# A change to a kernel

A Trainium2 kernel in raw Bass. Each change is traced through the code before it is run; then its result is given, and at the end why.

## The inputs

From the reference program:

~~~python
kernel_name = 'mk_adj_resnorm_d2_adj_r2_43e054'
_drawn_inputs = setup_inputs
def setup_inputs(seed: int=0):
    np.random.seed(seed)
    _w = jnp.asarray
    def _rec_inputs():
        import jax
        import jax.numpy as jnp
        _gk = jax.random.key(seed)
        x = -9.806e-05 + 1 * jax.random.normal(jax.random.fold_in(_gk, 1), (4096, 64), jnp.float32)
        _w = (1.0 + jnp.arange(4096, dtype=jnp.float32)) ** (-0.5)
        _w = _w / _w.mean()
        _pij = jnp.clip(0.00195312 * _w[:, None] * _w[None, :], 0.0, 1.0)
        _a = jax.random.uniform(jax.random.fold_in(_gk, 2), (4096, 4096)) < _pij
        adj = _a.astype(jnp.int32)
        return (x, adj)
    x, adj = _rec_inputs()
    def _L0_gnn_setup():
        import jax, jax.numpy as jnp
        import numpy as np
        ALPHA = 0.2
        NEG_BIG = -9000000000000000.0
        key = jax.random.key(seed)
        k1, k2, k3, k4, k5 = jax.random.split(key, 5)
        N, M, F_in, F_out = (4096, 4096, 64, 64)
        item_embs = jax.random.normal(k1, (N, F_in), dtype=jnp.float32)
        entity_embs = jax.random.normal(k2, (M, F_in), dtype=jnp.float32)
        adj = jax.random.randint(k3, (N, M), 0, 2, dtype=jnp.int32)
        W = jax.random.normal(k4, (F_in, F_out), dtype=jnp.float32)
        a = jax.random.normal(k5, (2 * F_out, 1), dtype=jnp.float32)
        return {'item_embs': item_embs, 'entity_embs': entity_embs, 'adj': adj, 'W': W, 'a': a}
    _L0_gnn_all = _L0_gnn_setup()
    _L0_gnn_in = {k: v for k, v in _L0_gnn_all.items() if k in ('entity_embs', 'W', 'a')}
    del _L0_gnn_all
    def _L1_gnn_setup():
        import jax, jax.numpy as jnp
        import numpy as np
        N = 4096
        F_IN = 64
        F_OUT = 64
        ALPHA = 0.2
        NEG_INF = -9000000000000000.0
        key = jax.random.key(seed)
        k1, k2, k3, k4 = jax.random.split(key, 4)
        h = jax.random.normal(k1, (N, F_IN), dtype=jnp.float32)
        adj = jax.random.randint(k2, (N, N), 0, 2, dtype=jnp.int32)
        W = jax.random.normal(k3, (F_OUT, F_IN), dtype=jnp.float32) * (1.0 / np.sqrt(F_IN))
        a = jax.random.normal(k4, (2 * F_OUT,), dtype=jnp.float32) * (1.0 / np.sqrt(2 * F_OUT))
        return {'h': h, 'adj': adj, 'W': W, 'a': a}
    _L1_gnn_all = _L1_gnn_setup()
    _L1_gnn_in = {k: v for k, v in _L1_gnn_all.items() if k in ('W', 'a')}
    del _L1_gnn_all
    return {'x': x, 'adj': adj, 'L0_gnn_entity_embs': _L0_gnn_in['entity_embs'], 'L0_gnn_W': _L0_gnn_in['W'], 'L0_gnn_a': _L0_gnn_in['a'], 'L1_gnn_W': _L1_gnn_in['W'], 'L1_gnn_a': _L1_gnn_in['a']}
def setup_inputs(seed=0):
    import zlib
    import numpy as np
    out = dict(_drawn_inputs(seed))
    spreads = {}
    factors = {}
    for name, (base, spread) in spreads.items():
        noise = np.random.default_rng([zlib.crc32(name.encode()), seed]).standard_normal(out[name].shape)
        drawn = base * np.exp(spread * noise) if base else spread * noise
        out[name] = jnp.asarray(drawn.astype(out[name].dtype))
    for name, factor in factors.items():
        out[name] = (out[name] * factor).astype(out[name].dtype)
    return out
~~~

## The kernel

This version passes the check below. Parts that the changes do not touch are left out, as marked.

~~~python
from contextlib import ExitStack
import concourse.bass as bass
from concourse import mybir
ALU = mybir.AluOpType
ACT = mybir.ActivationFunctionType
AX = mybir.AxisListType
F32 = mybir.dt.float32
BF16 = mybir.dt.bfloat16
I32 = mybir.dt.int32
U8 = mybir.dt.uint8
P = 128
SLOPE = 0.2
EPS = 1e-5
SHRINK = 2.0 ** -40
BIG = 2.0 ** 60
def two_attention_layers(nc, x, adj, e, eT, xT, w0T, a0, w1, w1T, a1, out):
    N, F = x.shape
    T = N // P
    GT = 8
    G = T // GT
    GW = GT * P
    H = N // 2
    BANK = 512
    VW = F + 1
    SIX = 6
    LEAD = GT // 2 * SIX
    with ExitStack() as ctx:
        def sb(name, shape, dt):
            return ctx.enter_context(nc.sbuf_tensor(name, shape, dt))
        def sem(name):
            return ctx.enter_context(nc.semaphore(name))
        absent = sb("absent", [P, 2 * GT, N], BF16)
        edges = sb("edges", [P, 2, H], I32)
# ... lines 34 to 41 stand in the diff
        attended = sb("attended", [P, GT, VW], F32)
        tmp = sb("tmp", [P, 2, GT, F], F32)
        tmp_a, tmp_b = tmp[:, 0, :, :], tmp[:, 1, :, :]
        acc_sb = tmp[0:VW, :, :, :].rearrange("p a k f -> p (a k f)")
        ident = sb("ident", [P, P], F32)
        ident_b = sb("ident_b", [P, P], BF16)
        minus_big = sb("minus_big", [P, P], BF16)
# ... lines 49 to 60 stand in the diff
        u_parts = sb("u_parts", [P, GT, 3], BF16)
# ... lines 62 to 74 stand in the diff
        eT_sb = absent[0:F, GT:GT + 2, :].rearrange("p a b -> p (a b)").bitcast(F32)
        xT_sb = absent[0:F, GT + 2:GT + 4, :].rearrange("p a b -> p (a b)").bitcast(F32)
        weights_in = sem("weights_in")
        nodes_in = sem("nodes_in")
        columns_in = sem("columns_in")
        chunk_in = [sem("chunk_in0"), sem("chunk_in1")]
        chunk_masked = sem("chunk_masked")
        consts_made = sem("consts_made")
        ones_made = sem("ones_made")
# ... lines 84 to 93 stand in the diff
        row_low = sem("row_low")
        lowest_made = sem("lowest_made")
        pool_step = sem("pool_step")
# ... lines 97 to 99 left out
        spread_kept = sem("spread_kept")
# ... lines 101 to 103 left out
        scored = sem("scored")
        exped = sem("exped")
        used = sem("used")
        acc_kept = sem("acc_kept")
        acc_turned = sem("acc_turned")
        attended_made = sem("attended_made")
        den_made = sem("den_made")
        neg_made = sem("neg_made")
        neg_exped = sem("neg_exped")
# ... lines 113 to 118 stand in the diff
        block = ctx.enter_context(nc.Block())
        def by_tile(a):
# ... lines 121 to 131 stand in the diff
                        sp.wait_ge(chunk_masked, 2 * T * layer + 2 * t + half - 1)
                    sp.dma_start(edges[:, half, :],
# ... lines 134 to 149 stand in the diff
            steps = [0]
            def mine(ins):
                steps[0] += 1
                ins.then_inc(pool_step, 1)
                pool.wait_ge(pool_step, steps[0])
            mine(pool.memset(ident[:, :], 0.0))
            mine(pool.affine_select(out=ident[:, :], in_=ident[:, :], compare_op=ALU.not_equal,
                                    fill=1.0, base=0, pattern=[[-1, P]], channel_multiplier=1))
            mine(pool.tensor_copy(ident_b[:, :], ident[:, :]))
            mine(pool.tensor_scalar(minus_big[:, :], ident[:, :], -BIG, None, ALU.mult))
# ... lines 160 to 170 stand in the diff
                    pool.wait_ge(scored, T * (n - 1))
# ... lines 172 to 178 stand in the diff
                cols = slice(g * GT, (g + 1) * GT)
# ... lines 180 to 190 stand in the diff
                mine(pool.tensor_tensor(mz[:, 0, :], mz[:, 5, :], u_parts[:, :, 0], ALU.subtract))
                mine(pool.tensor_copy(u_parts[:, :, 1], mz[:, 0, :]))
                mine(pool.tensor_tensor(mz[:, 1, :], mz[:, 0, :], u_parts[:, :, 1], ALU.subtract))
                pool.tensor_copy(u_parts[:, :, 2], mz[:, 1, :]).then_inc(parts_made, 1)
                pool.wait_ge(parts_made, n + 1)
            def wide(column):
# ... lines 197 to 203 stand in the diff
                pool.wait_ge(sum_kept, layer + 1)
                mine(pool.tensor_tensor(
                    tmp_a[:, :, :], value_sum[:, 0:F].unsqueeze(1).to_broadcast([P, GT, F]),
                    wide(empty[:, n % 2, :]), ALU.mult))
                mine(pool.tensor_tensor(tmp_b[:, :, :], attended[:, :, 0:F], tmp_a[:, :, :], ALU.add))
                pool.wait_ge(den_made, 2 * (n + 1))
                mine(pool.tensor_tensor(tmp_a[:, :, :], tmp_b[:, :, :], wide(dens[:, 1, :]), ALU.mult))
                h, other = tmp_a, tmp_b
                if layer == 0:
                    mine(pool.tensor_tensor(tmp_b[:, :, :], tmp_a[:, :, :], here, ALU.add))
                    h, other = tmp_b, tmp_a
                pool.tensor_scalar(other[:, :, :], h[:, :, :], 0.0, None, ALU.min).then_inc(neg_made, 1)
                mine(pool.tensor_scalar(h[:, :, :], h[:, :, :], 0.0, -1.0, ALU.max, ALU.add))
                pool.wait_ge(neg_exped, n + 1)
                mine(pool.tensor_tensor(h[:, :, :], h[:, :, :], other[:, :, :], ALU.add))
                pool.tensor_tensor(here, here, h[:, :, :], ALU.add).then_inc(y_made, 1)
                pool.wait_ge(mean_made, n + 1)
                mine(pool.tensor_scalar(stats[:, 1, :], stats[:, 0, :], 1.0 / F, None, ALU.mult))
                mine(pool.tensor_tensor(here, here, wide(stats[:, 1, :]), ALU.subtract))
                pool.tensor_tensor(tmp_a[:, :, :], here, here, ALU.mult).then_inc(square_made, 1)
                pool.wait_ge(var_made, n + 1)
                mine(pool.tensor_scalar(stats[:, 3, :], stats[:, 2, :], 1.0 / F, EPS, ALU.mult, ALU.add))
                mine(pool.tensor_tensor(stats[:, 1, :], stats[:, 3, :], half_neg[:, :], ALU.pow))
                pool.tensor_tensor(here, here, wide(stats[:, 1, :]), ALU.mult).then_inc(normed, 1)
            for layer in range(2):
                columns(layer)
                diagonal(layer, 0)
                guard(layer, 0)
                for g in range(G):
                    if g + 1 < G:
                        diagonal(layer, g + 1)
                    if g > 0:
# ... lines 236 to 242 stand in the diff
                act.wait_ge(chunk_in[half], 16 * T * layer + 16 * (t + 1))
# ... lines 244 to 271 stand in the diff
                               ).then_inc(spread_kept, 1)
            def keep_rows(n):
                act.wait_ge(rows_done, n + 1)
                at = 32 * (n % 2)
                nc.scalar.copy(u_rows[at:at + 3, :], misc[0:3, :, :].rearrange("p a b -> p (a b)")
# ... lines 277 to 283 stand in the diff
                    act.wait_ge(normed, n)
                nc.scalar.copy(acc_sb, acc[0:VW, :, :].rearrange("p a b -> p (a b)")
                               ).then_inc(acc_kept, 1)
            def keep_attended(n):
                act.wait_ge(acc_turned, n + 1)
                nc.scalar.copy(attended[:, :, :].rearrange("p (a k) f -> p a (k f)", a=2),
                               misc[:, :, 0:4 * VW]).then_inc(attended_made, 1)
            def exp_neg(layer, g):
                n = layer * G + g
                act.wait_ge(neg_made, n + 1)
                it = tmp_a if layer == 0 else tmp_b
                nc.scalar.activation(it[:, :, :], it[:, :, :], ACT.Exp).then_inc(neg_exped, 1)
            def group(layer, g):
                n = layer * G + g
                nxt = n + 1
                incoming = nxt < 2 * G
# ... lines 300 to 320 stand in the diff
                    for i in range(2):
# ... lines 322 to 335 stand in the diff
                    group(layer, g)
# ... lines 337 to 342 stand in the diff
            dve.memset(pick[:, :, :], 0.0).then_inc(ones_made, 1)
            dve.memset(u_rows[:, :], 0.0).then_inc(ones_made, 1)
            dve.wait_ge(ones_made, 3)
            dve.memset(pick[0:3, 0, :], 1.0).then_inc(ones_made, 1)
            dve.memset(pick[32:35, 1, :], 1.0).then_inc(ones_made, 1)
            dve.wait_ge(weights_in, 16 * 5)
            for layer in range(2):
# ... lines 350 to 384 stand in the diff
                dve.wait_ge(attended_made, n + 1)
                dve.scalar_tensor_tensor(out=dens[:, 0, :], in0=empty[:, n % 2, :], scalar=float(N),
                                         in1=attended[:, :, F], op0=ALU.mult,
                                         op1=ALU.add).then_inc(den_made, 1)
                dve.wait_ge(den_made, 2 * n + 1)
                dve.reciprocal(dens[:, 1, :], dens[:, 0, :]).then_inc(den_made, 1)
            def row_sums(layer, g, second):
# ... lines 392 to 435 stand in the diff
            pe.wait_ge(weights_in, 16 * 5)
            pe.wait_ge(reps_made, 2)
# ... lines 438 to 443 left out
            pe.wait_ge(weights_kept, 1)
            pe.wait_ge(columns_in, 32)
            def node0():
# ... lines 447 to 494 stand in the diff
                                     start=True, stop=True)
                last.then_inc(spread_done, 1)
            def rows(n):
                pe.wait_ge(parts_made, n + 1)
                pe.wait_ge(spread_kept, n + 1)
                for k in range(GT):
                    last = pe.matmul(misc[0:3, k // 4, (k % 4) * P:(k % 4 + 1) * P],
                                     u_parts[:, k, :], ident_b[:, :], start=True, stop=True)
                last.then_inc(rows_done, 1)
                pe.wait_ge(rows_kept, n + 1)
# ... lines 505 to 516 left out
            def use(n, jt, slot, first):
                pe.wait_ge(exped, n * T + jt + 1)
                for b in range(2):
                    last = pe.matmul(acc[0:VW, b, :], values_now[:, slot, :],
                                     probs[:, slot, b * BANK:(b + 1) * BANK],
                                     start=first, stop=False, skip_group_check=True)
                last.then_inc(used, 1)
# ... lines 524 to 537 stand in the diff
                    n = layer * G + g
                    for jt in range(2):
# ... lines 540 to 542 left out
                    if g > 0:
                        pe.wait_ge(acc_kept, n)
# ... lines 545 to 567 stand in the diff
    from concourse import mybir as _mybir
    from concourse.bass_utils import run_bass_kernel_spmd as _run
    nc = _bacc.Bacc("TRN2", target_bir_lowering=False, num_devices=1)
    x, e = _np.asarray(x), _np.asarray(L0_gnn_entity_embs)
    w0, w1 = _np.asarray(L0_gnn_W), _np.asarray(L1_gnn_W)
# ... lines 573 to 587 left out
~~~

## The check

Each version is built for the chip and then run in the instruction-level simulator with its race detector on. The run must end, and the outputs must be finite and agree with the reference within bounds. A version can fail by a data race, a semaphore race, a deadlock, NaN or inf, wrong values, a read of memory that it has not written, or a refusal by the build. The simulator fills memory that was never written with NaN and refuses most reads of bytes that still belong to an earlier tile.

## Change 1, to the kernel above

~~~diff
--- before.py
+++ after.py
@@ -34,8 +34,9 @@
         d_row = sb("d_row", [P, N], F32)
         s_row = sb("s_row", [P, 2, GW], F32)
         probs = sb("probs", [P, 2, GW], F32)
-        nodes = sb("nodes", [P, T, F], F32)
-        values = sb("values", [P, T, VW], F32)
+        nodes = sb("nodes", [P, T, VW], F32)
+        entities = sb("entities", [P, T, VW], F32)
+        values = [entities, nodes]
         values_now = sb("values_now", [P, 2, VW], F32)
         unused = sb("unused", [P, H], U8)
         u_rows = sb("u_rows", [P, GW], BF16)
@@ -49,12 +50,11 @@
         ones = sb("ones", [P, P], F32)
         pick = sb("pick", [P, 2, P], BF16)
         value_sum = sb("value_sum", [P, VW], F32)
-        d_col = sb("d_col", [P, T], F32)
-        nd8_col = sb("nd8_col", [P, T], F32)
-        s_col = sb("s_col", [P, T], F32)
-        s8_col = sb("s8_col", [P, T], F32)
-        s2_col = sb("s2_col", [P, T], F32)
-        low = sb("low", [P, 2, GT], F32)
+        d_col = sb("d_col", [P, 2, T], F32)
+        nd8_col = sb("nd8_col", [P, 2, T], F32)
+        s_col = sb("s_col", [P, 2, T], F32)
+        s8_col = sb("s8_col", [P, 2, T], F32)
+        low = sb("low", [P, 3, GT], F32)
         lowest = sb("lowest", [P, GT], F32)
         empty = sb("empty", [P, 2, GT], F32)
         mz = sb("mz", [P, 6, GT], F32)
@@ -62,13 +62,14 @@
         dens = sb("dens", [P, 2, GT], F32)
         stats = sb("stats", [P, 4, GT], F32)
         half_neg = sb("half_neg", [P, GT], F32)
-        w0T_sb, w1_sb = tmp_b[0:F, 0, :], tmp_b[0:F, 1, :]
+        w0T_sb, w1_sb, w1T_sb = tmp_b[0:F, 0, :], tmp_b[0:F, 1, :], tmp_b[0:F, 3, :]
         a_sb = tmp_b[0:F, 2, 0:4].rearrange("f (l c) -> f l c", l=2)
         a_rep = tmp_a[0:F, 0:4, :].rearrange("f (l h) c -> f l (h c)", l=2)
-        w_rep = sb("w_rep", [F, 2, P], F32)
-        w_src = sb("w_src", [F, 2], F32)
-        into1 = sb("into1", [F, F + 2], F32)
-        turned = probs[0:F, :, 0:BANK]
+        sum_rep = tmp_a[0:VW, 0:2, :].rearrange("f a b -> f (a b)")
+        w_rep = [tmp_b[0:F, 4:6, :].rearrange("f a b -> f (a b)"),
+                 sb("w_rep", [F, P], F32)[:, :]]
+        w_cols = sb("w_cols", [F, 2, 2], F32)
+        turner = sb("turner", [VW, VW], F32)
         work = [ctx.enter_context(nc.psum_tensor(f"work{i}", [P, GW], F32)) for i in range(2)]
         acc = ctx.enter_context(nc.psum_tensor("acc", [P, 2, BANK], F32))
         misc = ctx.enter_context(nc.psum_tensor("misc", [P, 2, BANK], F32))
@@ -84,10 +85,13 @@
         reps_made = sem("reps_made")
         weights_done = sem("weights_done")
         weights_kept = sem("weights_kept")
+        row_turner_made = sem("row_turner_made")
         turned_done = sem("turned_done")
         turned_kept = sem("turned_kept")
         node_done = sem("node_done")
         node_kept = sem("node_kept")
+        sum_col_done = sem("sum_col_done")
+        sum_rep_made = sem("sum_rep_made")
         sum_done = sem("sum_done")
         sum_kept = sem("sum_kept")
         cols_made = sem("cols_made")
@@ -113,6 +117,9 @@
         y_made = sem("y_made")
         mean_made = sem("mean_made")
         square_made = sem("square_made")
+        finish_step = sem("finish_step")
+        spread_var_made = sem("spread_var_made")
+        last_scale_made = sem("last_scale_made")
         var_made = sem("var_made")
         normed = sem("normed")
         stored = sem("stored")
@@ -121,11 +128,10 @@
             return a.rearrange("(t p) f -> p t f", p=P)
         @block.sync
         def _(sp):
-            for to, frm in ((w0T_sb, w0T), (w1_sb, w1), (into1[:, 0:F], w1T),
-                            (a_sb[:, 0, :], a0), (a_sb[:, 1, :], a1)):
+            for to, frm in ((w0T_sb, w0T), (a_sb[:, 0, :], a0), (w1_sb, w1), (a_sb[:, 1, :], a1),
+                            (w1T_sb, w1T)):
                 sp.dma_start(to, frm).then_inc(weights_in, 16)
             sp.dma_start(eT_sb, eT).then_inc(columns_in, 16)
-            sp.dma_start(xT_sb, xT).then_inc(columns_in, 16)
             def load_tile(layer, t, first):
                 for half in range(2):
                     if not first:
@@ -134,16 +140,19 @@
                                  adj[bass.ds(t * P, P), half * H:(half + 1) * H]
                                  ).then_inc(chunk_in[half], 16)
             load_tile(0, 0, True)
-            sp.dma_start(nodes[:, :, :], by_tile(x)).then_inc(nodes_in, 16)
-            sp.dma_start(values[:, :, 0:F], by_tile(e)).then_inc(nodes_in, 16)
-            with sp.Fori(1, T) as t:
+            sp.dma_start(xT_sb, xT).then_inc(columns_in, 16)
+            with sp.Fori(1, GT) as t:
+                load_tile(0, t, False)
+            sp.dma_start(entities[:, :, 0:F], by_tile(e)).then_inc(nodes_in, 16)
+            sp.dma_start(nodes[:, :, 0:F], by_tile(x)).then_inc(nodes_in, 16)
+            with sp.Fori(GT, T) as t:
                 load_tile(0, t, False)
             with sp.Fori(0, T) as t:
                 load_tile(1, t, False)
             for g in range(G):
                 sp.wait_ge(normed, G + g + 1)
                 sp.dma_start(by_tile(out)[:, g * GT:(g + 1) * GT, :],
-                             nodes[:, g * GT:(g + 1) * GT, :]).then_inc(stored, 16)
+                             nodes[:, g * GT:(g + 1) * GT, 0:F]).then_inc(stored, 16)
             sp.wait_ge(stored, 16 * G)
         @block.gpsimd
         def _(pool):
@@ -160,11 +169,10 @@
             pool.memset(half_neg[:, :], -0.5).then_inc(consts_made, 1)
             def columns(layer):
                 pool.wait_ge(node_kept, 8 * (layer + 1))
-                mine(pool.tensor_scalar(nd8_col[:, :], d_col[:, :], -(1 - SLOPE), None, ALU.mult))
-                mine(pool.tensor_scalar(s8_col[:, :], s_col[:, :], 1 - SLOPE, None, ALU.mult))
-                pool.tensor_scalar(s2_col[:, :], s_col[:, :], SLOPE, None,
+                mine(pool.tensor_scalar(s8_col[:, layer, :], s_col[:, layer, :], 1 - SLOPE, None,
+                                        ALU.mult))
+                pool.tensor_scalar(nd8_col[:, layer, :], d_col[:, layer, :], -(1 - SLOPE), None,
                                    ALU.mult).then_inc(cols_made, 1)
-                pool.wait_ge(cols_made, layer + 1)
             def diagonal(layer, g):
                 n = layer * G + g
                 if n >= 2:
@@ -172,7 +180,7 @@
                 pool.tensor_tensor(
                     s_row[:, n % 2, :].rearrange("p (k q) -> p k q", k=GT),
                     ident[:, :].unsqueeze(1).to_broadcast([P, GT, P]),
-                    s8_col[:, g * GT:(g + 1) * GT].unsqueeze(2).to_broadcast([P, GT, P]),
+                    s8_col[:, layer, g * GT:(g + 1) * GT].unsqueeze(2).to_broadcast([P, GT, P]),
                     ALU.mult).then_inc(diag_made, 1)
             def guard(layer, g):
                 n = layer * G + g
@@ -180,11 +188,12 @@
                 pool.wait_ge(lowest_made, n + 1)
                 mine(pool.tensor_scalar(empty[:, n % 2, :], lowest[:, :], 0.5, None, ALU.is_gt))
                 mine(pool.tensor_scalar(mz[:, 0, :], lowest[:, :], -1.0 / SHRINK, None, ALU.mult))
-                mine(pool.tensor_tensor(mz[:, 1, :], mz[:, 0, :], s_col[:, cols], ALU.add))
+                mine(pool.tensor_tensor(mz[:, 1, :], mz[:, 0, :], s_col[:, layer, cols], ALU.add))
                 mine(pool.tensor_scalar(mz[:, 2, :], mz[:, 1, :], 0.0, SLOPE, ALU.min, ALU.mult))
                 mine(pool.tensor_scalar(mz[:, 3, :], mz[:, 1, :], 0.0, None, ALU.max))
                 mine(pool.tensor_tensor(mz[:, 4, :], mz[:, 2, :], mz[:, 3, :], ALU.add))
-                mine(pool.tensor_tensor(mz[:, 5, :], s2_col[:, cols], mz[:, 4, :], ALU.subtract))
+                mine(pool.tensor_scalar(mz[:, 0, :], s_col[:, layer, cols], SLOPE, None, ALU.mult))
+                mine(pool.tensor_tensor(mz[:, 5, :], mz[:, 0, :], mz[:, 4, :], ALU.subtract))
                 if n >= 1:
                     pool.wait_ge(rows_done, n)
                 mine(pool.tensor_copy(u_parts[:, :, 0], mz[:, 5, :]))
@@ -197,7 +206,7 @@
                 return column.unsqueeze(2).to_broadcast([P, GT, F])
             def finish(layer, g):
                 n = layer * G + g
-                here = nodes[:, g * GT:(g + 1) * GT, :]
+                here = nodes[:, g * GT:(g + 1) * GT, 0:F]
                 pool.wait_ge(attended_made, n + 1)
                 if n == 0:
                     pool.wait_ge(nodes_in, 32)
@@ -236,7 +245,9 @@
                         finish(layer, g - 1)
                     if g + 1 < G:
                         guard(layer, g + 1)
-                finish(layer, G - 1)
+                pool.wait_ge(spread_var_made, layer + 1)
+                pool.tensor_tensor(stats[:, 1, :], stats[:, 3, :], half_neg[:, :],
+                                   ALU.pow).then_inc(last_scale_made, 1)
         @block.scalar
         def _(act):
             def mask_chunk(layer, t, k, half):
@@ -244,28 +255,29 @@
                 nc.scalar.activation(absent[:, k, half * H:(half + 1) * H], edges[:, half, :],
                                      ACT.Relu, bias=1.0, scale=-1.0).then_inc(chunk_masked, 1)
             def exp_step(layer, g, jt, slot, wait_used):
-                act.wait_ge(scored, (layer * G + g) * T + jt + 1)
-                step_used = (layer * G + g) * T + jt - 1
+                n = layer * G + g
+                act.wait_ge(scored, n * T + jt + 1)
                 if wait_used:
-                    act.wait_ge(used, step_used)
-                nc.scalar.copy(values_now[:, slot, :],
-                               values[:, bass.ds(jt, 1), :].rearrange("p a f -> p (a f)"))
+                    act.wait_ge(used, n * T + jt - 1)
+                nc.scalar.copy(values_now[:, slot, :], values[layer][:, bass.ds(jt, 1), :]
+                               .rearrange("p a f -> p (a f)"))
                 nc.scalar.activation(probs[:, slot, :], work[slot][:, :], ACT.Exp,
-                                     bias=d_col[:, bass.ds(jt, 1)]).then_inc(exped, 1)
-            def keep_node(layer):
+                                     bias=d_col[:, layer, bass.ds(jt, 1)]).then_inc(exped, 1)
+            def keep_node0():
                 for c in range(T // 4):
                     tiles = slice(4 * c, 4 * c + 4)
-                    act.wait_ge(node_done, 8 * layer + c + 1)
-                    if layer == 0:
-                        nc.scalar.copy(d_col[:, tiles], acc[:, c % 2, 0:4])
-                        nc.scalar.copy(s_col[:, tiles], acc[:, c % 2, 4:8])
-                    else:
-                        got = acc[:, c % 2, 0:4 * (F + 2)].rearrange("p (t f) -> p t f", t=4)
-                        nc.scalar.copy(values[:, tiles, 0:F], got[:, :, 0:F])
-                        nc.scalar.copy(d_col[:, tiles], got[:, :, F])
-                        nc.scalar.copy(s_col[:, tiles], got[:, :, F + 1])
+                    act.wait_ge(node_done, c + 1)
                     nc.scalar.mul(d_row[:, c * BANK:(c + 1) * BANK], work[c % 2][:, 0:BANK],
-                                  -SHRINK).then_inc(node_kept, 1)
+                                  -SHRINK)
+                    nc.scalar.copy(d_col[:, 0, tiles], acc[:, c % 2, 0:4])
+                    nc.scalar.copy(s_col[:, 0, tiles], acc[:, c % 2, 4:8]).then_inc(node_kept, 1)
+            def keep_node1(c):
+                tiles = slice(4 * c, 4 * c + 4)
+                act.wait_ge(node_done, 8 + c + 1)
+                got = misc[:, 0, 0:8].rearrange("p (t c) -> p t c", t=4)
+                nc.scalar.mul(d_row[:, c * BANK:(c + 1) * BANK], misc[:, 1, :], -SHRINK)
+                nc.scalar.copy(d_col[:, 1, tiles], got[:, :, 0])
+                nc.scalar.copy(s_col[:, 1, tiles], got[:, :, 1]).then_inc(node_kept, 1)
             def keep_spread(n):
                 act.wait_ge(spread_done, n + 1)
                 nc.scalar.copy(s_row[:, n % 2, :], misc[:, :, :].rearrange("p a b -> p (a b)")
@@ -277,7 +289,7 @@
                                ).then_inc(rows_kept, 1)
             def keep_sum(layer):
                 act.wait_ge(sum_done, layer + 1)
-                nc.scalar.copy(value_sum[:, :], misc[:, 0, 0:VW]).then_inc(sum_kept, 1)
+                nc.scalar.copy(value_sum[:, :], misc[:, 1, 0:VW]).then_inc(sum_kept, 1)
             def keep_acc(n):
                 act.wait_ge(used, T * (n + 1))
                 if n > 0:
@@ -300,21 +312,35 @@
                 nlayer, ng = nxt // G, nxt % G
                 if incoming and nxt >= 2:
                     act.wait_ge(filled, T * (nxt - 1))
-                def six(q, first):
+                def six(q, after):
                     for i in range(SIX):
-                        exp_step(layer, g, q * SIX + i, i % 2, n > 0 or not first or i > 1)
-                        if first and i == 0 and g > 0:
-                            keep_acc(n - 1)
-                        if first and i == 4 and g > 0:
-                            keep_attended(n - 1)
+                        exp_step(layer, g, q * SIX + i, i % 2, n > 0 or "start" not in after or i > 1)
+                        for task in after.get(i, ()):
+                            task()
                         if incoming and i < 4:
                             k = q * 2 + i // 2
                             mask_chunk(nlayer, k + ng * GT, k + (nxt % 2) * GT, i % 2)
-                six(0, True)
-                with act.Fori(1, GT // 2) as q:
-                    six(q, False)
+                early = {"start": ()}
+                if g > 0:
+                    early[0] = (lambda: keep_acc(n - 1),)
+                    early[4] = (lambda: keep_attended(n - 1),)
+                six(0, early)
+                if n == G - 1:
+                    six(1, {2: (lambda: keep_node1(0),), 5: (lambda: exp_neg(layer, g - 1),)})
+                    six(2, {0: (lambda: keep_node1(1),), 4: (lambda: keep_node1(2),)})
+                    six(3, {2: (lambda: keep_node1(3),)})
+                    for jt in range(LEAD, T):
+                        exp_step(layer, g, jt, jt % 2, True)
+                        if jt in (26, 30):
+                            keep_node1(4 + (jt - 26) // 4)
+                    return
+                six(1, {})
                 if g > 0:
                     exp_neg(layer, g - 1)
+                if g == 0:
+                    keep_sum(layer)
+                with act.Fori(2, GT // 2) as q:
+                    six(q, {})
                 if g + 1 < G:
                     keep_spread(n + 1)
                 with act.Fori(LEAD // 2, T // 2) as q:
@@ -322,14 +348,16 @@
                         exp_step(layer, g, q * 2 + i, i, True)
                 if g + 1 < G:
                     keep_rows(n + 1)
-            keep_node(0)
-            with act.Fori(0, GT) as k:
+            with act.Fori(0, 2) as k:
                 for half in range(2):
                     mask_chunk(0, k, k, half)
+            keep_node0()
+            with act.Fori(2, GT) as k:
+                for half in range(2):
+                    mask_chunk(0, k, k, half)
+            act.wait_ge(nodes_in, 32)
+            act.wait_ge(ones_made, 7)
             for layer in range(2):
-                if layer == 1:
-                    keep_node(1)
-                keep_sum(layer)
                 keep_spread(layer * G)
                 keep_rows(layer * G)
                 for g in range(G):
@@ -337,6 +365,9 @@
                 keep_acc(layer * G + G - 1)
                 keep_attended(layer * G + G - 1)
                 exp_neg(layer, G - 1)
+                if layer == 0:
+                    keep_node1(6)
+                    keep_node1(7)
         @block.vector
         def _(dve):
             dve.memset(ones[:, :], 1.0).then_inc(ones_made, 1)
@@ -350,35 +381,44 @@
                 dve.tensor_scalar(a_rep[:, layer, :], ones[0:F, :], a_sb[:, layer, 1:2], None,
                                   ALU.mult).then_inc(reps_made, 1)
             dve.wait_ge(weights_done, 1)
-            dve.tensor_copy(w_rep[:, 0, :], misc[0:F, 0, 0:P])
-            dve.tensor_copy(w_rep[:, 1, :], misc[0:F, 0, P:2 * P])
-            dve.tensor_copy(into1[:, F:F + 1], misc[0:F, 0, P:P + 1])
-            dve.tensor_copy(into1[:, F + 1:F + 2], misc[0:F, 0, 2 * P + 1:2 * P + 2])
-            dve.tensor_copy(w_src[:, 0:1], misc[0:F, 0, 2 * P:2 * P + 1]).then_inc(weights_kept, 1)
-            dve.wait_ge(nodes_in, 32)
-            dve.memset(values[:, :, F:F + 1], 1.0).then_inc(ones_made, 1)
-            def lowest_of_chunk(layer, g, k, half):
-                n = layer * G + g
-                c = 2 * (n * GT + k) + half
-                dve.wait_ge(chunk_masked, c + 1)
-                if c > 0:
-                    dve.wait_ge(row_low, c)
+            for layer in range(2):
+                dve.tensor_copy(w_rep[layer], misc[0:F, 0, layer * P:(layer + 1) * P])
+                dve.tensor_copy(w_cols[:, layer, 0:1], misc[0:F, 0, layer * P:layer * P + 1])
+                last = dve.tensor_copy(w_cols[:, layer, 1:2],
+                                       misc[0:F, 0, 2 * P + layer:2 * P + layer + 1])
+            last.then_inc(weights_kept, 1)
+            dve.tensor_copy(turner[0:F, 0:F], w1T_sb).then_inc(row_turner_made, 1)
+            dve.memset(turner[0:F, F:VW], 0.0).then_inc(row_turner_made, 1)
+            dve.memset(turner[F:VW, 0:F], 0.0).then_inc(row_turner_made, 1)
+            dve.memset(turner[F:VW, F:VW], 1.0).then_inc(row_turner_made, 1)
+            dve.memset(entities[:, :, F:VW], 1.0).then_inc(ones_made, 1)
+            dve.memset(nodes[:, :, F:VW], 1.0).then_inc(ones_made, 1)
+            chunks = [0]
+            def lowest_of_piece(n, k, piece, start, width):
+                dve.wait_ge(chunk_masked, 2 * (n * GT + k) + (start + width) // H)
+                if chunks[0]:
+                    dve.wait_ge(row_low, chunks[0])
+                cols = slice(start, start + width)
                 dve.tensor_tensor_reduce(
-                    out=unused[:, :], in0=absent[:, (n % 2) * GT + k, half * H:(half + 1) * H],
-                    in1=d_row[:, half * H:(half + 1) * H], scale=1.0, scalar=BIG,
-                    op0=ALU.add, op1=ALU.min,
-                    accum_out=low[:, half, k:k + 1]).then_inc(row_low, 1)
-            def lowest_of_group(layer, g):
-                n = layer * G + g
-                dve.wait_ge(row_low, 2 * GT * (n + 1))
-                dve.tensor_tensor(lowest[:, :], low[:, 0, :], low[:, 1, :],
-                                  ALU.min).then_inc(lowest_made, 1)
+                    out=unused[:, 0:width], in0=absent[:, (n % 2) * GT + k, cols],
+                    in1=d_row[:, cols], scale=1.0, scalar=BIG, op0=ALU.add, op1=ALU.min,
+                    accum_out=low[:, piece, k:k + 1]).then_inc(row_low, 1)
+                chunks[0] += 1
+            def lowest_of_group(n, pieces):
+                dve.wait_ge(row_low, chunks[0])
+                ins = dve.tensor_tensor(lowest[:, :], low[:, 0, :], low[:, 1, :], ALU.min)
+                if pieces == 3:
+                    ins.then_inc(row_low, 1)
+                    chunks[0] += 1
+                    dve.wait_ge(row_low, chunks[0])
+                    ins = dve.tensor_tensor(lowest[:, :], lowest[:, :], low[:, 2, :], ALU.min)
+                ins.then_inc(lowest_made, 1)
             def score_step(layer, g, jt):
                 n = layer * G + g
                 step = n * T + jt
                 dve.wait_ge(filled, step + 1)
                 dve.scalar_tensor_tensor(out=work[jt % 2][:, :], in0=s_row[:, n % 2, :],
-                                         scalar=nd8_col[:, jt:jt + 1], in1=work[jt % 2][:, :],
+                                         scalar=nd8_col[:, layer, jt:jt + 1], in1=work[jt % 2][:, :],
                                          op0=ALU.max, op1=ALU.add).then_inc(scored, 1)
             def denominator(layer, g):
                 n = layer * G + g
@@ -392,44 +432,105 @@
                 n = layer * G + g
                 if not second:
                     dve.wait_ge(y_made, n + 1)
-                    dve.tensor_reduce(stats[:, 0, :], nodes[:, g * GT:(g + 1) * GT, :], AX.X,
+                    dve.tensor_reduce(stats[:, 0, :], nodes[:, g * GT:(g + 1) * GT, 0:F], AX.X,
                                       ALU.add).then_inc(mean_made, 1)
                 else:
                     dve.wait_ge(square_made, n + 1)
                     dve.tensor_reduce(stats[:, 2, :], tmp_a[:, :, :], AX.X,
                                       ALU.add).then_inc(var_made, 1)
-            def turn_nodes():
-                for c in range(T // 4):
-                    dve.wait_ge(turned_done, c + 1)
-                    dve.tensor_copy(turned[:, c % 2, :],
-                                    misc[0:F, c % 2, :]).then_inc(turned_kept, 1)
+            def keep_turned(c):
+                dve.wait_ge(turned_done, c + 1)
+                dve.tensor_copy(d_row[0:F, c * BANK:(c + 1) * BANK],
+                                misc[0:F, 0, :]).then_inc(turned_kept, 1)
+            def spread_sum(layer):
+                dve.wait_ge(sum_col_done, layer + 1)
+                dve.tensor_scalar(sum_rep, ones[0:VW, :], misc[0:VW, 0, 0:1], None,
+                                  ALU.mult).then_inc(sum_rep_made, 1)
+            finish_steps = [0]
+            def mine(ins):
+                finish_steps[0] += 1
+                ins.then_inc(finish_step, 1)
+                dve.wait_ge(finish_step, finish_steps[0])
+            def wide(column, width=F):
+                return column.unsqueeze(2).to_broadcast([P, GT, width])
+            def finish_last(layer):
+                n = layer * G + G - 1
+                here = nodes[:, (G - 1) * GT:T, 0:F]
+                dve.wait_ge(attended_made, n + 1)
+                mine(dve.tensor_tensor(
+                    tmp_a[:, :, :], value_sum[:, 0:F].unsqueeze(1).to_broadcast([P, GT, F]),
+                    wide(empty[:, n % 2, :]), ALU.mult))
+                denominator(layer, G - 1)
+                mine(dve.tensor_tensor(tmp_b[:, :, :], attended[:, :, 0:F], tmp_a[:, :, :], ALU.add))
+                dve.wait_ge(den_made, 2 * (n + 1))
+                mine(dve.tensor_tensor(tmp_a[:, :, :], tmp_b[:, :, :], wide(dens[:, 1, :]), ALU.mult))
+                h, other = tmp_a, tmp_b
+                if layer == 0:
+                    mine(dve.tensor_tensor(tmp_b[:, :, :], tmp_a[:, :, :], here, ALU.add))
+                    h, other = tmp_b, tmp_a
+                dve.tensor_scalar(other[:, :, :], h[:, :, :], 0.0, None, ALU.min).then_inc(neg_made, 1)
+                mine(dve.tensor_scalar(h[:, :, :], h[:, :, :], 0.0, -1.0, ALU.max, ALU.add))
+                dve.wait_ge(neg_exped, n + 1)
+                mine(dve.tensor_tensor(h[:, :, :], h[:, :, :], other[:, :, :], ALU.add))
+                dve.tensor_tensor(here, here, h[:, :, :], ALU.add).then_inc(y_made, 1)
+                row_sums(layer, G - 1, False)
+                dve.wait_ge(mean_made, n + 1)
+                mine(dve.tensor_scalar(stats[:, 1, :], stats[:, 0, :], 1.0 / F, None, ALU.mult))
+                mine(dve.tensor_tensor(here, here, wide(stats[:, 1, :]), ALU.subtract))
+                dve.tensor_tensor(tmp_a[:, :, :], here, here, ALU.mult).then_inc(square_made, 1)
+                row_sums(layer, G - 1, True)
+                dve.wait_ge(var_made, n + 1)
+                dve.tensor_scalar(stats[:, 3, :], stats[:, 2, :], 1.0 / F, EPS, ALU.mult,
+                                  ALU.add).then_inc(spread_var_made, 1)
+                dve.wait_ge(last_scale_made, layer + 1)
+                dve.tensor_tensor(here, here, wide(stats[:, 1, :]), ALU.mult).then_inc(normed, 1)
+            Q = N // 4
             for layer in range(2):
-                if layer == 1:
-                    turn_nodes()
-                dve.wait_ge(node_kept, 8 * (layer + 1))
-                for k in range(GT):
-                    for half in range(2):
-                        lowest_of_chunk(layer, 0, k, half)
-                lowest_of_group(layer, 0)
+                if layer == 0:
+                    dve.wait_ge(node_kept, 8)
+                    for k in range(GT):
+                        for half in range(2):
+                            lowest_of_piece(0, k, half, half * H, H)
+                    lowest_of_group(0, 2)
                 dve.wait_ge(cols_made, layer + 1)
                 for g in range(G):
-                    dve.wait_ge(spread_kept, layer * G + g + 1)
+                    n = layer * G + g
+                    dve.wait_ge(spread_kept, n + 1)
                     for jt in range(T):
                         score_step(layer, g, jt)
+                        if g == 0 and jt == 7:
+                            spread_sum(layer)
                         if g > 0 and jt == 6:
                             denominator(layer, g - 1)
-                        if g > 0 and jt == 27:
+                        if g > 0 and jt == 16:
                             row_sums(layer, g - 1, False)
-                        if g > 0 and jt == 30:
+                        if g > 0 and jt == 19:
                             row_sums(layer, g - 1, True)
-                        i = jt - 2
-                        if g + 1 < G and 0 <= i < LEAD and i % 3 < 2:
-                            lowest_of_chunk(layer, g + 1, i // 3, i % 3)
-                        if g + 1 < G and i == LEAD:
-                            lowest_of_group(layer, g + 1)
-                denominator(layer, G - 1)
-                row_sums(layer, G - 1, False)
-                row_sums(layer, G - 1, True)
+                        if g + 1 < G:
+                            for c in range(2 * GT):
+                                if jt == 2 + c * 13 // 8:
+                                    lowest_of_piece(n + 1, c // 2, c % 2, c % 2 * H, H)
+                            if jt == 27:
+                                lowest_of_group(n + 1, 2)
+                        if n == G - 1:
+                            if jt in (6, 10, 14, 18, 24, 28):
+                                keep_turned((6, 10, 14, 18, 24, 28).index(jt))
+                            if jt == 22:
+                                dve.wait_ge(node_kept, 8 + 4)
+                            if 22 <= jt < 30:
+                                lowest_of_piece(n + 1, jt - 22, 0, 0, H)
+                if layer == 0:
+                    dve.wait_ge(node_kept, 8 + 6)
+                    for k in range(GT):
+                        lowest_of_piece(G, k, 1, H, Q)
+                finish_last(layer)
+                if layer == 0:
+                    keep_turned(6)
+                    keep_turned(7)
+                    dve.wait_ge(node_kept, 8 + 8)
+                    for k in range(GT):
+                        lowest_of_piece(G, k, 2, H + Q, Q)
+                    lowest_of_group(G, 3)
         @block.tensor
         def _(pe):
             pe.wait_ge(ones_made, 5)
@@ -447,48 +548,57 @@
                 for c in range(T // 4):
                     if c >= 2:
                         pe.wait_ge(node_kept, c - 1)
-                    pe.matmul(work[c % 2][:, 0:BANK], w_rep[:, 0, :],
+                    pe.matmul(work[c % 2][:, 0:BANK], w_rep[0],
                               eT_sb[:, c * BANK:(c + 1) * BANK], start=True, stop=True)
                     for i in range(4):
                         t = 4 * c + i
                         pe.matmul(acc[:, c % 2, i:i + 1], eT_sb[:, t * P:(t + 1) * P],
-                                  w_rep[:, 0, 0:1], start=True, stop=True)
+                                  w_cols[:, 0, 0:1], start=True, stop=True)
                         last = pe.matmul(acc[:, c % 2, 4 + i:5 + i], xT_sb[:, t * P:(t + 1) * P],
-                                         w_src[:, 0:1], start=True, stop=True)
+                                         w_cols[:, 0, 1:2], start=True, stop=True)
                     last.then_inc(node_done, 1)
-            def node1():
-                pe.wait_ge(consts_made, 1)
-                pe.wait_ge(attended_made, G)
-                for c in range(T // 4):
-                    pe.wait_ge(normed, c // 2 + 1)
-                    if c >= 2:
-                        pe.wait_ge(turned_kept, c - 1)
-                    for i in range(4):
-                        last = pe.transpose(misc[0:F, c % 2, i * P:(i + 1) * P],
-                                            nodes[:, 4 * c + i, :], ident[:, :])
-                    last.then_inc(turned_done, 1)
-                    pe.wait_ge(turned_kept, c + 1)
-                    if c >= 2:
-                        pe.wait_ge(node_kept, 8 + c - 1)
-                    pe.matmul(work[c % 2][:, 0:BANK], w_rep[:, 1, :], turned[:, c % 2, :],
-                              start=True, stop=True)
-                    for i in range(4):
-                        last = pe.matmul(acc[:, c % 2, i * (F + 2):(i + 1) * (F + 2)],
-                                         turned[:, c % 2, i * P:(i + 1) * P], into1[:, :],
-                                         start=True, stop=True)
-                    last.then_inc(node_done, 1)
+            def turn_nodes(c):
+                pe.wait_ge(normed, c // 2 + 1)
+                if c == 0:
+                    pe.wait_ge(consts_made, 1)
+                if c > 0:
+                    pe.wait_ge(node_kept, 8 + c)
+                pe.wait_ge(attended_made, G - 1 if c < 6 else G)
+                pe.wait_ge(lowest_made, G)
+                for i in range(4):
+                    last = pe.transpose(misc[0:F, 0, i * P:(i + 1) * P],
+                                        nodes[:, 4 * c + i, 0:F], ident[:, :])
+                last.then_inc(turned_done, 1)
+            def node1(c):
+                pe.wait_ge(turned_kept, c + 1)
+                pe.matmul(misc[:, 1, :], w_rep[1], d_row[0:F, c * BANK:(c + 1) * BANK],
+                          start=True, stop=True)
+                for i in range(4):
+                    t = 4 * c + i
+                    last = pe.matmul(misc[:, 0, 2 * i:2 * i + 2], d_row[0:F, t * P:(t + 1) * P],
+                                     w_cols[:, 1, :], start=True, stop=True)
+                last.then_inc(node_done, 1)
             def sum_values(layer):
-                pe.wait_ge(node_kept, 8 * (layer + 1))
-                pe.wait_ge(ones_made, 6)
+                pe.wait_ge(nodes_in, 32)
+                pe.wait_ge(ones_made, 7)
                 for t in range(T):
-                    last = pe.matmul(misc[:, 0, 0:VW], ones[:, :], values[:, t, :],
+                    last = pe.matmul(misc[0:VW, 0, 0:1], values[layer][:, t, :], ones[:, 0:1],
                                      start=(t == 0), stop=(t == T - 1))
-                last.then_inc(sum_done, 1)
-                pe.wait_ge(sum_kept, layer + 1)
+                last.then_inc(sum_col_done, 1)
+            def spread_values(layer):
+                pe.wait_ge(sum_rep_made, layer + 1)
+                pe.wait_ge(row_turner_made, 4)
+                pe.matmul(misc[:, 1, 0:VW], sum_rep,
+                          ident[0:VW, 0:VW] if layer == 0 else turner[:, :],
+                          start=True, stop=True).then_inc(sum_done, 1)
             def spread(n):
                 pe.wait_ge(diag_made, n + 1)
                 if n % G >= 2:
                     pe.wait_ge(attended_made, n - 1)
+                if n % G == 1:
+                    pe.wait_ge(sum_kept, n // G + 1)
+                if n == G:
+                    pe.wait_ge(node_kept, 16)
                 for b in range(2):
                     last = pe.matmul(misc[:, b, :], ones[:, :],
                                      s_row[:, n % 2, b * BANK:(b + 1) * BANK],
@@ -524,14 +634,20 @@
             def turn_acc(n):
                 pe.wait_ge(acc_kept, n + 1)
                 for k in range(GT):
-                    last = pe.transpose(misc[:, k // 4, (k % 4) * VW:(k % 4 + 1) * VW],
-                                        acc_sb[:, k * P:(k + 1) * P], ident[0:VW, 0:VW])
+                    to = misc[:, k // 4, (k % 4) * VW:(k % 4 + 1) * VW]
+                    mine = acc_sb[:, k * P:(k + 1) * P]
+                    if n < G:
+                        last = pe.transpose(to, mine, ident[0:VW, 0:VW])
+                    else:
+                        last = pe.matmul(to, mine, turner[:, :], start=True, stop=True)
                 last.then_inc(acc_turned, 1)
+            def steps(n, a, b):
+                with pe.Fori(a // 2, b // 2) as q:
+                    for i in range(2):
+                        fill(n, q * 2 + i, i, False)
+                        use(n, q * 2 + i - 2, i, False)
             node0()
             for layer in range(2):
-                if layer == 1:
-                    node1()
-                sum_values(layer)
                 spread(layer * G)
                 rows(layer * G)
                 for g in range(G):
@@ -545,23 +661,29 @@
                     for jt in range(2, 4):
                         fill(n, jt, jt % 2, False)
                         use(n, jt - 2, jt % 2, jt == 2)
-                    if g > 0:
-                        turn_acc(n - 1)
-                    with pe.Fori(2, LEAD // 2) as q:
-                        for i in range(2):
-                            fill(n, q * 2 + i, i, False)
-                            use(n, q * 2 + i - 2, i, False)
+                    tasks = {4: (turn_acc, n - 1)} if g > 0 else {}
+                    if g == 0:
+                        tasks[6], tasks[10] = (sum_values, layer), (spread_values, layer)
                     if g + 1 < G:
-                        spread(n + 1)
-                    with pe.Fori(LEAD // 2, T // 2) as q:
-                        for i in range(2):
-                            fill(n, q * 2 + i, i, False)
-                            use(n, q * 2 + i - 2, i, False)
-                    if g + 1 < G:
-                        rows(n + 1)
+                        tasks[LEAD], tasks[T] = (spread, n + 1), (rows, n + 1)
+                    if n == G - 1:
+                        for c, at in enumerate((6, 10, 14, 18, 24, 28)):
+                            tasks[at], tasks[at + 2] = (turn_nodes, c), (node1, c)
+                    done = 4
+                    for at in sorted({*tasks, T}):
+                        if at > done:
+                            steps(n, done, at)
+                        if at in tasks:
+                            task, what = tasks[at]
+                            task(what)
+                        done = at
                 for jt in range(T - 2, T):
                     use(layer * G + G - 1, jt, jt % 2, False)
                 turn_acc(layer * G + G - 1)
+                if layer == 0:
+                    for c in (6, 7):
+                        turn_nodes(c)
+                        node1(c)
 def kernel(x, adj, L0_gnn_entity_embs, L0_gnn_W, L0_gnn_a, L1_gnn_W, L1_gnn_a):
     import numpy as _np
     import concourse.bacc as _bacc
~~~

### Trace

1. The diff in order.
 - Allocations: `nodes` grows to [P,T,VW], `entities` is new, and `values = [entities, nodes]`. The column tables gain a layer axis. `w1T_sb`, `sum_rep` and `w_rep[0]` alias `tmp`. `turner` is new.
 - Semaphores: `row_turner_made`, `sum_col_done`, `sum_rep_made`, `finish_step`, `spread_var_made`, `last_scale_made`.
 - SP: the order of loads changes, and the output reads columns 0:F.
 - Pool: `columns`, `diagonal` and `guard` index by layer. The last `finish` leaves only the `pow` on Pool.
 - ACT: `exp_step` copies from `values[layer]`. `keep_node1` is interleaved into n=3. `keep_sum` and `exp_neg` move.
 - DVE: turner, minimum pieces, `keep_turned`, `spread_sum`, `finish_last`.
 - PE: `turn_nodes`/`node1` in n=3, sums as a column, `turner` in `turn_acc`, and a task table.

2. Constants: N=4096, T=32, GT=8, G=4, LEAD=24. Thus n runs 0..7, and `n == G - 1` means n=3.

3. Aliases in `tmp`. `sum_rep` is written by DVE after score 7 of n=0 or n=4, and read by `spread_values` before fill 10. The next `keep_acc` waits on `used` of the whole group, which PE increments later. `w1T_sb` is read before `row_turner_made` reaches 4, and PE waits for that in `spread_values(0)`, before `keep_acc(0)`. `w_rep[0]` is read by `node0`, also earlier. These uses are ordered.

4. First bytes. `entities` columns 0:F come by DMA and column F by memset. `nodes` is filled the same way. ACT waits `nodes_in` 32 and `ones_made` 7, where 3+2+2 increments give 7. The memset and DMA bytes are disjoint. `turner` is covered by four writes starting at partitions 0 and 64.

5. Does the interleaving in n=3 deadlock? c=0: turn before fill 6, DVE keeps it after score 6, `node1(0)` before fill 8, ACT keeps it after exp 8, turn(1) before fill 10 waits `node_kept` 9. Middle, c=3: turn at 18, node at 20, kept after exp 20, and DVE waits 12 after score 22. c=4 at 24 needs `normed` 3. `finish(0,2)` gets its row sums after scores 16 and 19, both before 24. c=5: turn 28, node 30, kept after exp 30. No cycle.

6. Could `(start + width) // H` wait too little? For piece 1 of n=4 it is (2048+1024)//2048 = 1, so half 1 of tile k is not covered by that wait. DVE has waited `node_kept` 14 beforehand, incremented by `keep_node1(5)` after exp 30. All masks of n=3 are issued by exp 21, and the Trainium skill gives ScalarE a strict FIFO queue. The suspicion closes there.

7. `misc` in the tail: turn(6) waits `attended_made` 4, `normed` 4 and `node_kept` 14. turn(7) waits 15, and `spread(4)` waits 16. DVE computes pieces, finishes, then keeps turned 6 and 7. Pool supplies `last_scale_made` before it waits on `node_kept` 16. That chain advances.

8. Shared counters: `normed`, `neg_made`, `y_made` and `square_made` take increments 1..3 from Pool and 4 from DVE. `finish_last(0)` starts after `attended_made` 4, which needs `keep_acc(3)` and so `normed` 3. Pool's fifth follows `node_kept` 16, which follows `normed` 4. The increments are ordered.

9. The moved read in `exp_step`: `nc.scalar.copy(values_now[:, slot, :], values[layer][:, bass.ds(jt, 1), :]...`. In layer 0 the source is `entities`, which nothing rewrites. In layer 1 it is `nodes`. Every group n=4..7 reads all 32 tiles of it. Pool's `finish` writes the same tensor: `here = nodes[:, g * GT:(g + 1) * GT, 0:F]`, then `pool.tensor_tensor(here, here, h..., ALU.add)`, the mean subtraction and the scale. Before the change, layer 1 read a separate `values`. What now separates these writes from the reads?

10. n=5: `finish(1,0)` writes tiles 0..7. It first waits `neg_exped` 5. ACT issues `exp_neg(1,0)` after `six(1, {})`, that is after steps 0..11, so tiles 0..7 have been copied already in this group. No race here.

11. n=6: `finish(1,1)` writes tiles 8..15. Its wait is `pool.wait_ge(neg_exped, n + 1)` with n=5, so 6. ACT raises it after the copies of steps 0..11. The copies of tiles 12, 13, 14 and 15 follow in `with act.Fori(2, GT // 2) as q: six(q, {})`. They wait on `scored` and `used`. DVE reaches `row_sums(..., False)`, with its `y_made` wait, only after score 16. Nothing through score 15 makes ACT wait for Pool's write, and Pool's `neg_exped` wait does not cover copies 12..15. Does `keep_acc(5)` help? It waits only `normed` 5, the previous group's. PE's `fill` lines are partly left out, but a fill leading to score 12 would have to wait on the finish of n=5, and no printed semaphore use suggests this. Pool's write of tiles 12..15 and ACT's read of them therefore have no order in either direction.

12. n=7: `finish(1,2)` writes tiles 16..23 after `neg_exped` 7, raised again after step 11. ACT reads tiles 16..23 at steps 16..23. Scores up to 16 precede the `y_made` wait, so tile 16 has no order against the add. The variance wait comes only after score 19, and the final scale is not waited for by these reads. The overlap recurs over more tiles.

13. Values apart from timing: group n=6 reads tiles 0..7 after `finish(1,0)` has replaced them with final outputs. That order is fixed, because `guard(1,2)` follows `finish(1,0)` on Pool and feeds `rows(6)` and `keep_rows(6)`. Layer 1 must weight its original input rows, and the adjacency favours low indices. Groups 2 and 3 of the output would be wrong on every schedule.

14. Weighing: allocation, column tables, turned-node schedule and new counters close. Two faults share one cause, that `nodes` serves both as the layer 1 values and as the in-place result. The values are wrong in any case, but that shows only in the comparison at the end. The unordered Pool write and ACT read of tiles 12..15 in n=6 exist on every schedule, and the race detector meets them during the run. The forecast is a data race, with wrong values as the runner-up.

Verdict before the run: it fails with a data race (chance of passing: 4 in 100).

### Result

The version failed with a data race.

~~~text
RaceCondition: Single-core race (core 0)
WRITE(nodes) without proper synchronization with prior op READ(nodes) which is Activation instruction #611, but this WRITE is only synchronized with Activation instructions through #610.
Prior Instruction I-2418 : ACT TensorCopy out=[dt.float32@values_now_set:[[130, 128], [1, 65]]] in=[dt.float32@nodes_set:R[Activation_tmp_2423][[2080, 128], [1, 65]]] 
Current Instruction I-515 :  PL TensorTensor wait:S[pool_step]>=134 out=[dt.float32@nodes_set+520:[[2080, 128], [65, 8], [1, 64]]] in=[dt.float32@nodes_set+520:[[2080, 128], [65, 8], [1, 64]], dt.float32@tmp_set:[[1024, 128], [1, 512]]] op=AluOpType.add  update:S[y_made]++1
~~~

## Trying a fix

Steps 9, 11 and 13 found it. The Pool write at `nodes_set+520` starts at tile 8 (520 / 65), so it is the `y_made` add of `finish(1, 1)`; Activation instruction #611 is the `values_now` copy. Layer 1 results need another tensor, and `entities` is idle by then.

~~~diff
--- before.py
+++ after.py
@@ -153,5 +153,5 @@
                 sp.wait_ge(normed, G + g + 1)
                 sp.dma_start(by_tile(out)[:, g * GT:(g + 1) * GT, :],
-                             nodes[:, g * GT:(g + 1) * GT, 0:F]).then_inc(stored, 16)
+                             entities[:, g * GT:(g + 1) * GT, 0:F]).then_inc(stored, 16)
             sp.wait_ge(stored, 16 * G)
         @block.gpsimd
@@ -226,5 +226,7 @@
                 pool.wait_ge(neg_exped, n + 1)
                 mine(pool.tensor_tensor(h[:, :, :], h[:, :, :], other[:, :, :], ALU.add))
-                pool.tensor_tensor(here, here, h[:, :, :], ALU.add).then_inc(y_made, 1)
+                there = values[1 - layer][:, g * GT:(g + 1) * GT, 0:F]
+                pool.tensor_tensor(there, here, h[:, :, :], ALU.add).then_inc(y_made, 1)
+                here = there
                 pool.wait_ge(mean_made, n + 1)
                 mine(pool.tensor_scalar(stats[:, 1, :], stats[:, 0, :], 1.0 / F, None, ALU.mult))
@@ -433,5 +435,6 @@
                 if not second:
                     dve.wait_ge(y_made, n + 1)
-                    dve.tensor_reduce(stats[:, 0, :], nodes[:, g * GT:(g + 1) * GT, 0:F], AX.X,
+                    dve.tensor_reduce(stats[:, 0, :],
+                                      values[1 - layer][:, g * GT:(g + 1) * GT, 0:F], AX.X,
                                       ALU.add).then_inc(mean_made, 1)
                 else:
@@ -473,5 +476,7 @@
                 dve.wait_ge(neg_exped, n + 1)
                 mine(dve.tensor_tensor(h[:, :, :], h[:, :, :], other[:, :, :], ALU.add))
-                dve.tensor_tensor(here, here, h[:, :, :], ALU.add).then_inc(y_made, 1)
+                there = values[1 - layer][:, (G - 1) * GT:T, 0:F]
+                dve.tensor_tensor(there, here, h[:, :, :], ALU.add).then_inc(y_made, 1)
+                here = there
                 row_sums(layer, G - 1, False)
                 dve.wait_ge(mean_made, n + 1)
~~~

In layer 1 `nodes` is only read, so all four groups weight the same rows, while sums, normalisation and store use `entities`. Its layer 0 readers finish before `attended_made` 5. Layer 0 still lands in `nodes`. No space or semaphore count changes. The remaining risk is a fault in groups n = 6 and 7, which the stopped run did not complete, or wrong values in the new turned sums. Chance of passing: 88 in 100.

The patched version passed the check.

The pass confirms that with layer 1 results in `entities` the run ends, no race is reported and the values agree; the patched version was not run on a chip. The patch cures the fault and adds no wait. It gives up only the in-place update of `nodes` in layer 1. The sums, `finish_last` and the store follow the move, and no run tested these hunks one by one.

## Why change 1 failed

The deciding rule, that a write must be ordered after the earlier reads of its bytes, is the message's. Before the change a separate `values`, filled by `keep_node(1)`, kept the layer 1 reads apart from the writes of `finish`.

A chip is harmed too: the Trainium skill's architecture page calls engines independent processors ordered only by semaphores, and group n=6 reads tiles 0 to 7 after `finish(1, 0)` replaced them, on every schedule (not run).

The trace in hindsight. The forecast was right. Step 11 decided it: Pool's wait for `neg_exped` 6 covers only the copies of steps 0 to 11, which agrees with a last synchronized instruction just before the copy. Step 11 rested partly on `fill`, whose lines are left out; the result settles that nothing there orders this pair. The wrong values of step 13 follow from the printed order but no run shows them; the patched version does not have that fault, because `nodes` keeps its layer 1 rows. The pairs of step 12 were not reported either, since the run stopped first.

To carry over. When a change merges a per-layer input copy with the tensor that is updated in place, list every later group that still reads it. For each such read, find what orders it before or after the write, and whether it needs the old value.
